# A change to a kernel

A Trainium2 kernel in Tile. Each change is traced through the code before it is run; then its result is given, and at the end why.

## The inputs

The reference program's inputs, by name, type and shape:

~~~text
x: float32 [16, 256, 320]
ctx_2048: float32 [16, 256, 512]
fside_S_0: float32 [256]
L0_xattn_Wq: float32 [320, 320]
L0_xattn_Wk: float32 [512, 320]
L0_xattn_Wv: float32 [512, 320]
L0_xattn_Wk_ip: float32 [512, 320]
L0_xattn_Wv_ip: float32 [512, 320]
L0_xattn_Wout: float32 [320, 320]
L0_xattn_bout: float32 [320]
L1_xattn_W_q: float32 [320, 320]
L1_xattn_W_k: float32 [512, 320]
L1_xattn_W_v: float32 [512, 320]
L1_xattn_W_k_ip: float32 [512, 320]
L1_xattn_W_v_ip: float32 [512, 320]
L1_xattn_W_out: float32 [320, 320]
L1_xattn_b_out: float32 [320]
~~~

## The kernel

This version passes the check below. Parts that the changes do not touch are left out, as marked.

~~~python
from contextlib import ExitStack
import concourse.bass as bass
import concourse.tile as tile
from concourse import mybir
from concourse.masks import make_identity
from concourse._compat import with_exitstack
F32 = mybir.dt.float32
FR = mybir.dt.float32r
AF = mybir.ActivationFunctionType
ALU = mybir.AluOpType
AX = mybir.AxisListType
PSUM = bass.MemoryType.PSUM
DRAM = bass.MemoryType.DRAM
B = 16
S = 256
H = 20
HP = 24
D = 16
CP = 384
E = 512
T0 = 77
NIP = 4
BI = B * NIP
T1 = S - NIP
DUP = S // 2 - NIP
SCALE = 0.25
EPS2 = 1e-24
NG = H // 4
# ... lines 29 to 34 stand in the diff
def RAMP(t):
    return t if t < -5 or t > 3 else (t + 5) * 0.375
PINNED = {getattr(mybir.EngineType, e) for e in ("PE",)}
BANKS = {"T": 2, "P": 1, "X": 3}
@with_exitstack
def xattn2(
    ctx: ExitStack,
    tc: tile.TileContext,
    xT_d: bass.AP,
    cT_d: bass.AP,
    cip_d: bass.AP,
    cipT_d: bass.AP,
    mk_d: bass.AP,
    wq0_d: bass.AP,
    wk0_d: bass.AP,
    wki0_d: bass.AP,
# ... lines 51 to 56 left out
    wki1_d: bass.AP,
# ... lines 58 to 65 left out
    out_d: bass.AP,
):
    nc = tc.nc
    f = lambda ap: ap.bitcast(F32)
    mm = nc.tensor.matmul
    def dma(out, in_):
        nc.sync.dma_start(*(f(ap) if ap.dtype == FR else ap for ap in (out, in_)))
    const = ctx.enter_context(tc.tile_pool(name="const", bufs=1))
    dram = ctx.enter_context(tc.tile_pool(name="dram", bufs=1, space=DRAM))
    ps = ctx.enter_context(tc.tile_pool(name="ps", bufs=2, space=PSUM))
    sb = ctx.enter_context(tc.tile_pool(name="sb", bufs=2))
    def bank(tag="X"):
# ... lines 78 to 84 stand in the diff
        size = 1
        for d in shape[1:]:
            size *= d
        if tag not in slots:
            slots[tag] = [0, dtype] + [const_tile([128, max(size, words.get(tag, 0))], f"{tag}_{i}", dtype) for i in range(bufs)]
        n, kind, *ring = slots[tag]
        assert kind == dtype and len(ring) == bufs, tag
        slots[tag][0] += 1
        t = ring[n % bufs][: shape[0], :size]
        names = "abcd"[: len(shape) - 1]
        if len(names) > 1:
            t = t.rearrange(f"p ({' '.join(names)}) -> p {' '.join(names)}", **dict(zip(names, shape[1:])))
# ... lines 97 to 103 stand in the diff
    make_identity(nc, ident)
    ident_r = const_tile([128, 128], "ident_r", FR)
    nc.scalar.copy(ident_r, ident)
    tmask = const_tile([128, 7], "tmask")
    dma(tmask, tmask_d)
    anchors = {}
    def queued(inst, *behind):
        for other in behind or [anchors.get(inst.ins.engine)]:
            if other is not None:
                tc.add_manual_dep(
                    inst.ins, other.ins.name, mybir.DependencyInfo(mybir.DependencyClass.NoSync, mybir.DependencyReason.DATA), reason="order"
                )
        return inst
    def anchor(inst):
        anchors[inst.ins.engine] = inst
# ... lines 119 to 126 stand in the diff
            if len(tags) > 1:
                new = () if i else range(len(parts))
            else:
                new = range(i + 1 if i else 0, min(i + 2, len(parts)))
            if i:
                halves(*ahead.pop(0), eng, wait)
            for j in new:
                src, hi, lo = parts[j]
                raw = buf(tags[j // 2 % len(tags)], [128, 512], bufs=2)
                shape = src.shape
                raw = raw[:, : shape[1]] if len(shape) == 2 else raw.rearrange("p (k n) -> p k n", k=shape[1])
                dma(raw, src)
                ahead.append((hi, lo, raw))
# ... lines 140 to 157 stand in the diff
            while sum(w[3] == tag for w in waiting) == rings[tag]:
                halves(*waiting.pop(0)[:3])
            raw = buf(tag, [128, 512], bufs=rings[tag])
            raw = raw[:, : src.shape[1]] if len(src.shape) == 2 else raw.rearrange("p (k n) -> p k n", k=src.shape[1])
            dma(raw, src)
            waiting.append((hi, lo, raw, tag))
        for w in waiting:
            halves(*w[:3])
    def prod(out, lhs, rhs, kt):
        terms = [(k, a, b) for k in range(kt) for a, b in ((0, 0), (0, 1), (1, 0))]
        first = last = None
        for i, (k, a, b) in enumerate(terms):
# ... lines 170 to 175 stand in the diff
            src = cT_d[:, b * S : (b + n) * S].rearrange("(k p) t -> p k t", p=128)[:, k : k + 3 - n]
            ct = buf("cta" if n == 1 or k < 2 else "ctb", [128, 2, 512], FR, bufs=SIZES["CTA" if n == 1 or k < 2 else "CTB"], name="ct")
            split = lambda t: t.rearrange("p (k t) -> p k t", t=n * S)
            parts.append((src, split(ct[:, 0]), split(ct[:, 1])))
            tiles.append(ct)
        yield from in_turn(parts, wait, "rawc raw" if b == 2 and n == 2 else "rawc", nc.gpsimd if wait and b != 2 else nc.vector)
        if n == 2:
            return lambda s, k: tiles[k][:, s].rearrange("p (b t) -> p b t", b=2)
        return lambda s, k: tiles[k // 2][:, s, (k % 2) * S : (k % 2 + 1) * S]
# ... lines 185 to 211 stand in the diff
        + [(rows(wvi0_d, k), wvit[k // 2][:, 0, k % 2], wvit[k // 2][:, 1, k % 2], ("rawc", "raw")[k % 2]) for k in range(4)],
# ... lines 213 to 219 stand in the diff
    dma(ind0, ind0_d)
    ind0r = buf("mt", [8, S], FR, name="ind0r")[:2]
    nc.scalar.copy(ind0r, ind0)
    for i in range(SIZES["NR"]):
        nc.gpsimd.memset(f(ks[i]), 0.0)
        nc.gpsimd.memset(f(qs[i]), 0.0)
        dma(ks[i][XROW + T0 : KS0], ind0r.unsqueeze(1).to_broadcast([2, 4, S]))
    V0W, V1W = 17, 22
    vr = [buf("vr", [128, 3, H * V0W + 16], bufs=3) for i in range(3)]
    vcols = lambda v, w: v[:, :, : H * w].rearrange("p t (h e) -> p t h e", e=w)
    for v in vr:
        nc.gpsimd.memset(v, 0.0)
        for t in range(2):
            nc.vector.tensor_scalar_add(
                vcols(v, V0W)[:, t, :, 16], vcols(v, V0W)[:, t, :, 16], tmask[:, t : t + 1]
            )
        nc.vector.memset(vcols(v, V0W)[:, 2, :, 16], 1.0)
    mk = const_tile([128, 8], "mk")
    bo = const_tile([128, 2, 3], "bo")
    zone = const_tile([128, 32], "zone")
# ... lines 240 to 252 stand in the diff
            tiles = context(2 * c, 2, 0.25)
            yield next(tiles)
            get("v0", 2 * c - 1)
# ... lines 256 to 290 stand in the diff
        yield
    def values0_(b):
        ct, i = ct0[b // 2], b % 2
        V = vr[(b + 2) % 3]
        for t, (w,), lo, sc in ((0, wv0, 0, tmask[:, 0:1]), (1, wvi0, 0, tmask[:, 1:2]), (2, wvi0, 128, 1.0)):
            vp = bank()[:, :320]
            prod(vp, lambda s, k: ct(s, k)[:, i, lo : lo + 128], lambda s, k: w(s, k), 4)
            nc.scalar.activation(
                vcols(V, V0W)[:, t, :, 0:16], vp.rearrange("p (h d) -> p h d", d=D), AF.Copy, scale=sc
            )
            yield
        return V
    def tokens0(b):
        ct, i = ct0[b // 2], b % 2
        M = buf("M", [T0, 2, S], FR, bufs=SIZES["M"])
        nc.gpsimd.memset(f(M[:, :, :T0]), 0.0)
        gp = bank()
        lo = 64
        prod(gp[:T0, : S - lo], lambda s, k: ct(s, k)[:, i, :T0], lambda s, k: ct(s, k)[:, i, lo:S], 4)
        src = gp[:T0, T0 - lo : S - lo]
        nc.scalar.activation(M[:, 0, T0:], src, AF.Copy, scale=0.5)
        nc.vector.scalar_tensor_tensor(M[:, 1, T0:], src, 0.5, f(M[:, 0, T0:]), op0=ALU.mult, op1=ALU.subtract)
        yield
        return M
    w1, v1t, gmt = {}, [], []
    def weights1():
        cipn = buf("rawc", [128, 512], bufs=2, name="cipn")[:BI]
        dma(cipn, cip_d)
        hop = w1["hop"] = dram.tile([128, CP], F32, name="hop")
        dma(hop, bmask_d)
        yield
        sq = buf("rawc", [128, 512], bufs=2, name="sq")[:BI]
        nc.vector.tensor_mul(sq, cipn, cipn)
        nrm = rn[:BI, 0:1]
        nc.vector.tensor_reduce(nrm, sq, axis=AX.X, op=ALU.add)
        yield
        nc.vector.tensor_scalar_max(nrm, nrm, EPS2)
        nc.gpsimd.memset(rn[:BI, 1:2], -0.5)
        nc.gpsimd.tensor_tensor(nrm, nrm, rn[:BI, 1:2], op=ALU.pow)
        yield
        dg = buf("rawc", [128, 512], bufs=2, name="dg")[:BI]
        nc.vector.memset(dg[:, BI : BI + 128], 1.0)
        nc.vector.tensor_scalar_mul(dg[:, :BI], ident[:BI, :BI], nrm)
        yield
        rp = bank()
        mm(rp[:, :BI], dg[:, BI : BI + 128], dg[:, :BI], start=True, stop=True)
        nc.vector.tensor_copy(rn, rp[:, :BI])
        cip = w1["cip"] = buf("kst", [128, 2, 4, BI], FR, bufs=SIZES["KST"], name="cip")
        raw = buf("rawc", [128, 4, BI], bufs=2, name="cipT")
        dma(raw, cipT_d.rearrange("(k p) n -> p k n", p=128))
        yield
        halves(cip[:, 0], cip[:, 1], raw, nc.vector, True)
# ... lines 343 to 353 stand in the diff
        cip = w1["cip"]
        wv = w1["wv"] = buf("wC", [128, 2, 4, H * D + NIP], FR)
        parts = [(wv1_d[k * 128 : (k + 1) * 128], wv[:, 0, k, : H * D], wv[:, 1, k, : H * D]) for k in range(4)]
        yield from in_turn(parts, 0.3, "rawc")
        wvi1 = yield from weights_by_column(wvi1_d, 0.3, "rawc")
        vip = buf("rawc", [128, 512], bufs=2, name="vip")[:BI, :CP]
        for m in range(3):
            ms = slice(m * 128, m * 128 + 128)
            vp = bank()[:BI, :128]
            prod(vp, lambda s, k: cip[:, s, k], lambda s, k: wvi1(s, k, ms), 4)
            nc.vector.tensor_copy(vip[:, ms], vp)
            yield
        ind1 = buf("M", [2, 2, S], FR, bufs=SIZES["M"], name="ind")
        nc.scalar.activation(ind1, ident[:2, :2].unsqueeze(2).to_broadcast([2, 2, S]), AF.Copy, scale=-1.0)
        w1["ind"] = ind1
        w1["bmask"] = f(buf("kb", [128, CP], FR, name="bmask"))
        dma(w1["bmask"], w1["hop"])
        dma(vipd, vip)
        for i in range(2):
# ... lines 373 to 375 left out
            nc.vector.tensor_scalar_add(vcols(v, V1W)[:, 1, :, 16], vcols(v, V1W)[:, 1, :, 16], tmask[:, 2:3])
            v1t.append(v)
        yield
    def weights2():
        wq.append((yield from weights(wq1_d, "wE", tmask[:, 3:4], 0.3, "rawc")))
    def weights4(l):
        wo.append((yield from weights((wo0_d, wo1_d)[l], "wF", tmask[:, 4:5], (0.1, 0.3)[l], "rawc")))
    def weights3():
        gm = buf("vr", [128, 3 * (H * V0W + 16)], FR, bufs=3, name="gm")
        gm = gm[:, : 7 * 128].rearrange("p (g n) -> p g n", n=128)
        nc.gpsimd.memset(f(gm), 0.0)
        gmt.append(gm)
        yield
        if len(gmt) == 2:
            one, two = [buf("rs", [128, 2 * S], bufs=2, name="one") for i in range(2)]
            w1["vb"], w1["mhalf"] = one[:, :CP], one[:, CP : CP + NG * 8]
            w1["pT"], w1["pip"] = two[:, :S], two[:, S:].rearrange("p (f c) -> p f c", c=32)
            nc.vector.memset(w1["mhalf"], -0.5)
            nc.gpsimd.memset(w1["pip"], 0.0)
    ct1, doubled = {}, {}
# ... lines 396 to 408 stand in the diff
        wv = w1["wv"]
        two = [buf("tph", [128, 2, S], FR, bufs=2, name="two") for i in range(2)]
        twice = doubled[b] = lambda k: two[k // 2][:, k % 2, :T1]
        for k in range(4):
            nc.gpsimd.tensor_copy(wv[:, :, k, H * D :], f(ct(slice(None), k)[:, :, T1:]))
        for k in range(4):
            nc.scalar.activation(twice(k), f(ct(1, k)[:, :T1]), AF.Copy, scale=2.0)
        yield
    def tokens1(b):
        ct = ct1[b]
        V, G, wv = v1t[b % 2], gmt[b % 2], w1["wv"]
        vc = vcols(V, V1W)
        tm = tmask[:, 2:3]
        twice = doubled[b]
        rnb = rn[:, 4 * b : 4 * b + 4].unsqueeze(1).to_broadcast([128, H, NIP])
        for t, lo, sc in ((0, 0, 1.0), (1, DUP, tm)):
            vp = bank()[:, : H * D + NIP]
            prod(vp, lambda s, k: ct(s, k)[:, lo : lo + 128], lambda s, k: wv[:, s, k], 4)
            nc.scalar.activation(
                vc[:, t, :, 0:16], vp[:, : H * D].rearrange("p (h d) -> p h d", d=D), AF.Copy, scale=sc
            )
            ip = vp[:, H * D :].unsqueeze(1).to_broadcast([128, H, NIP])
# ... lines 431 to 435 left out
        for t, lo in ((0, 0), (1, DUP)):
# ... lines 437 to 440 left out
            if t == 0:
                across = buf("sp", [128, 128], bufs=2, name="across")
                nc.gpsimd.memset(across[:, :4], 0.0)
                nc.scalar.copy(G[:, 0, :], g[:, 0:128])
                nc.scalar.copy(G[:, 1, 4:], g[:, 128:T1])
                nc.vector.tensor_sub(G[:, 4, :], g[:, 0:128], f(G[:, 0, :]))
                nc.vector.tensor_sub(across[:, 4:], g[:, 128:T1], f(G[:, 1, 4:]))
            else:
                nc.scalar.activation(G[:, 2, :], g[:, 0:128], AF.Copy, scale=tm)
                nc.scalar.activation(G[:, 3, 4:], g[:, 128:T1], AF.Copy, scale=tm)
# ... lines 451 to 453 left out
                nc.vector.scalar_tensor_tensor(
                    G[:, 6, 4:], g[:, 128:T1], tm, f(G[:, 3, 4:]), op0=ALU.mult, op1=ALU.subtract
# ... lines 456 to 458 left out
                nc.vector.tensor_add(G[:, 5, :], g[:, S : S + 128], f(G[:, 5, :]))
            yield
        return V, G
    def split(src, neg, eng, tag):
        hl = buf(tag, [128, 5, S], FR)
        order = queued if tag == "hq" else lambda inst: inst
        order(nc.scalar.copy(hl[:, 0:3], src))
        order(eng.tensor_sub(hl[:, 3:5], src[:, 0:2], f(hl[:, 0:2])))
        order(nc.vector.scalar_tensor_tensor(hl[:, 2], f(hl[:, 2]), neg, src[:, 2], op0=ALU.mult, op1=ALU.add))
        return hl
    def project(l, w, a, evac):
# ... lines 470 to 491 stand in the diff
        return x
    def queries0(b):
        x = x0 if b == 0 else load(xT_d[b], "xq")
        yield
        xs = split(x, tmask[:, 5:6], nc.gpsimd if b else nc.vector, "hq")
        yield
# ... lines 498 to 504 stand in the diff
        tps = []
        for t in range(2):
            sf = bank()
            for k in range(3):
                qt = lambda h: qh[:, h, k, t * 128 : (t + 1) * 128]
                for h in range(2):
                    mm(sf[:, : 2 * NT].rearrange("p (s n) -> p s n", s=2), qt(h), kt[:, k], start=k + h == 0, stop=k + h == 3)
            sp = buf("sp", [128, T0], bufs=2)
            nc.scalar.copy(sp, sf[:, NT : NT + T0])
            nc.vector.tensor_add(sp, sp, sf[:, :T0])
            mz = buf("mx", [128, 2], bufs=2)
            mx, zs = mz[:, 0:1], mz[:, 1:2]
            nc.vector.tensor_reduce(mx, sp, axis=AX.X, op=ALU.max)
            nc.vector.tensor_scalar_mul(mx, mx, -SCALE)
            tps.append((sp, mx, sp, zs))
            yield
        for sp, mx, tp, zs in tps:
            nc.scalar.activation(tp, sp, AF.Exp, bias=mx, scale=SCALE, accum_out=zs)
        yield
        for sp, mx, tp, zs in tps:
# ... lines 525 to 527 left out
        tpp = bank()
        for t in range(2):
            nc.tensor.transpose(tpp[:T0, t * 128 : (t + 1) * 128], tps[t][2], ident)
        tph = buf("tph", [T0, 2, S], FR, bufs=2)
        nc.scalar.copy(tph[:, 0], tpp[:T0, :S])
        nc.vector.tensor_sub(tph[:, 1], tpp[:T0, :S], f(tph[:, 0]))
        yield
        rs = buf("rs", [128, 2, S], bufs=2)
        rp = bank().rearrange("p (t q) -> p t q", t=2)
        for t in range(2):
            mm(rp[:, t], mh[:, 0, t * 128 : (t + 1) * 128], tph[:, 1], start=True, stop=False)
            mm(rp[:, t], mh[:, 1, t * 128 : (t + 1) * 128], tph[:, 0], start=False, stop=True)
        nc.scalar.activation(rs, rp, AF.Exp, scale=SCALE)
        yield
        return qd, tph, rs, mh
    QK, P, W, R = {}, {}, {}, {}
# ... lines 544 to 555 stand in the diff
                    dma(Q[XROW : XROW + T0], tph[:, 0:1].to_broadcast([T0, 4, S]))
                else:
                    dma(K[XROW : XROW + T0, :, T0:], mh[:, 0:1, T0:].to_broadcast([T0, 4, S - T0]))
    def stacks1(k):
        b, g = divmod(k - NS, NG)
        n = 2 * SIZES["NR"]
        i = ((NS - SIZES["NR"]) % SIZES["NR"]) * 2 + (k - NS) % n
        Q, K = QK[k] = [x[i // 2 % SIZES["NR"]][:, 2 * (i % 2) : 2 * (i % 2) + 2] for x in (qs, ks)]
        get("k1", b)
# ... lines 565 to 575 stand in the diff
        if t == 0:
            maxes[k] = buf("mn", [128, 2, 4, 2], FR, bufs=2)
        mn = maxes[k]
        sp = scores()
        for h in range(4):
            mm(sp[:, h], Q[: XROW + T0, h, t * 128 : (t + 1) * 128], K[: XROW + T0, h], start=True, stop=True)
        nc.vector.tensor_reduce(mn[:, t, :, 0], sp[:, :, :T0], axis=AX.X, op=ALU.max)
        anchor(nc.vector.tensor_reduce(mn[:, t, :, 1], sp[:, :, T0:], axis=AX.X, op=ALU.max))
    def maxima0(k, queue=nc.scalar):
        Q, mn = QK[k][0], maxes[k]
        mp = bank()
        for t in range(2):
            mm(mp[:8, t * 128 : (t + 1) * 128], mn[:, t].rearrange("p h a -> p (h a)"), ident_r, start=True, stop=True)
        mt = buf("mt", [8, S], FR)
        nc.scalar.copy(mt, mp[:8, :S])
        for h in range(4):
            issues[k] = queue.dma_start(f(Q[XROW + T0 : KS0, h]), f(mt[2 * h : 2 * h + 2]))
    def turned0(k, t):
        rs = get("s0", k // NG)[2]
        Q, K = QK[k]
        for p in range(2):
            if t == 0:
                P[k, p] = buf("P", [128, 2, 2, S], bufs=SIZES["NP"])
        st = [bank("T").rearrange("p (h t) -> p h t", h=2) for p in range(2)]
# ... lines 600 to 608 left out
    def attend0(k):
        b, g = divmod(k, NG)
        v, pv = get("v0", b), bank("P")
# ... lines 612 to 638 left out
    def settle0(b, g, pv):
        hn = hsn
        nt = buf("nt", [128, 2, 8, 32], bufs=2)
        nc.vector.transpose(nt.rearrange("p a f c -> p (a f c)"), pv)
        rz = pv[:, :16].rearrange("p (a f) -> p a f", a=2)
        nc.vector.reciprocal(rz, nt[:, :, :, 16])
        nc.vector.tensor_mul(rz[:, 1], rz[:, 1], mk)
        tmp = buf("tmp", [128, 2, 8, 16], bufs=2)
        nc.vector.tensor_mul(tmp, nt[:, :, :, 0:16], rz.unsqueeze(3).to_broadcast([128, 2, 8, 16]))
        nc.gpsimd.tensor_add(hn[:, g // 2, :, g % 2], tmp[:, 0], tmp[:, 1])
        if g == NG - 1:
            nc.gpsimd.tensor_copy(hn[:, 2, :, 1], hn[:, 2, :, 0])
            later(0.45, lambda: gather(0, b))
    def gather(l, b):
        n = l * B + b - 1
        while n >= 0 and ("taken", n) not in results:
            step((f"c{n // B}", n % B))
        hT = buf("hT", [128, 3, S])
        for p in range(3):
            nc.vector.transpose(hT[:, p], hsn[:, p].rearrange("p f r d -> p (f r d)"))
        results["gathered", l, b] = hT
        return hT
    def finish(l, b, hT, resid, extra=None):
        if extra is not None:
            yield from extra(hT)
        if l:
            yield
        hh = split(hT, tmask[:, 6:7], nc.vector, "ho")
        results["taken", l * B + b] = True
# ... lines 668 to 676 stand in the diff
    def image_scores(k, t, sp):
        b, g = divmod(k - NS, NG)
        if (g, t) == (0, 0):
            image[b] = buf("sq", [128, 2, 4, NG * NIP], bufs=2)
        sq = image[b]
        nc.vector.tensor_copy(sq[:, t, :, NIP * g : NIP * (g + 1)], sp[:, :, T1:S])
        if (g, t) == (NG - 1, 1):
            sd = dram.tile([128, 2, 4, NG * NIP], F32, tag="sd", name="sd", bufs=2)
            dma(sd, sq)
            later(0.6, lambda: image_out(b, sd))
    def image_out(b, sd):
# ... lines 688 to 694 stand in the diff
        if a:
            if t == 0:
                maxes[k + 2] = buf("mn", [128, 4, 4], FR, bufs=2)[:, :2]
            sp = scores()
        def turned():
            for j in range(2):
                for u in range(2):
                    rows = slice(64 * u, 64 * u + KS1)
                    mm(st[u][:, j], c[1][rows, j, lo : lo + 128], c[0][rows, j], start=True, stop=True)
        def plain():
            for j in range(2):
                for u in range(2):
                    rows = slice(64 * u, 64 * u + XROW)
                    mm(sp[:, 2 * u + j], a[0][rows, j, t * 128 : (t + 1) * 128], a[1][rows, j], start=True, stop=True)
            image_scores(k + 2, t, sp)
            anchor(nc.vector.tensor_reduce(maxes[k + 2][:, t], sp[:, :, :T1], axis=AX.X, op=ALU.max))
        if c:
            st = [bank("T").rearrange("p (h t) -> p h t", h=2) for u in range(2)]
            lo = (0, DUP)[t]
# ... lines 714 to 721 left out
    def maxima1(k):
        Q, mn = QK[k][0], maxes[k]
# ... lines 724 to 726 left out
        mt = buf("mt", [8, S], FR)[:4].unsqueeze(1)
        nc.scalar.copy(mt[:, 0], mp[:4, :S])
        for u in range(2):
            nc.scalar.dma_start(
                f(Q[64 * u + XROW : 64 * u + KS1]), f(mt[2 * u : 2 * u + 2].to_broadcast([2, 2, S]))
            )
    def rounded1(k, u):
        R[k, u] = buf("ctb", [128, 2, 2, S], FR, bufs=SIZES["CTB"], name="ph")
        W[k, u] = buf("wB", [128, 2, 2, S], bufs=SIZES["WB"], name="wt")
        for t in range(2):
            nc.scalar.activation(R[k, u][:, t], P[k, u][:, t], AF.Copy, scale=0.5)
            anchor(nc.gpsimd.tensor_sub(W[k, u][:, t], P[k, u][:, t], f(R[k, u][:, t])))
    blocks = (((0, 0), (2, 1), (4, 0), (5, 1)), ((1, 0), (3, 1), (6, 1)))
    def norm1(k, u, n):
        gm = get("t1", k // NG - B)[1]
        yp = bank().rearrange("p (h t) -> p h t", h=2)
        for i, (gb, kt) in enumerate(blocks[n]):
            mm(yp, gm[:, gb], R[k, u][:, kt], start=i == 0, stop=i == len(blocks[n]) - 1)
        nc.vector.tensor_mul(W[k, u][:, n], yp, W[k, u][:, n])
    def attend1(k):
        pv = bank("P")
        ours, before = k < 2 * NS, k > NS
        if ours:
            b, g = divmod(k - NS, NG)
            v = get("t1", b)[0]
            for n in range(2):
                for s in range(4):
                    h = V1W * (4 * g + s)
# ... lines 755 to 768 stand in the diff
        mine = k < 2 * NS
        yield lambda: both1(k, 0)
        yield lambda: (attend0 if k == NS else attend1)(k - 1)
        yield lambda: both1(k, 1)
        yield lambda: maxima(k + 1)
        if last:
            yield lambda: norm1(last, 0, 0)
        yield 0.33
        if last:
            yield lambda: norm1(last, 0, 1)
        if mine:
            yield lambda: rounded1(k, 0)
        yield lambda: stacks(k + LEAD)
        if last:
            yield lambda: norm1(last, 1, 0)
        yield 0.67
        if last:
            yield lambda: norm1(last, 1, 1)
# ... lines 787 to 790 left out
    def settle1(k, pv):
        hn = hsn
        b, g = divmod(k - NS, NG)
# ... lines 794 to 812 left out
    def image_softmax(b, lo=0, hi=NG):
        gs, n = slice(lo, hi), hi - lo
        nt, si = norms[b][:, gs], image[b]
# ... lines 816 to 867 left out
    def open1(b):
# ... lines 869 to 873 left out
        qh, qd = yield from queries(1, xs)
        return qd
    results, tasks, clock, delayed = {}, {}, [-99.0], []
    def task(key, times, make, *needs):
        tasks[key] = [times, 0, make, needs, len(tasks)]
# ... lines 879 to 890 left out
    def get(*key):
        while key not in results:
            step(key)
        return results[key]
# ... lines 895 to 913 left out
    FIRST = {"k0": [-1, 0.2, 0.6, 0.6, 1, 1.2, 1.6, 1.6, 2, 2.2, 2.6], "s0": [-1, -1, -1, -1, -1, 0.2, 0.6]}
    for c in range(B // 2):
        n, k = 10 * c, [("k0", c)] if c else []
        task(("k0", c), FIRST["k0"] if c == 1 else shifted(n, -14.4, -13.3, -13, -12.4, -12, -11.4, -10.8, -9.8, -9.4, -8.8, -8.4), (lambda c=c: keys0(c)) if c else keys_first,
             *([("w4", 0)] if c > 1 else []))
        task(("q0", 2 * c), shifted(n, -11.8, -11, -10, -9, -8), lambda b=2 * c: queries0(b))
        task(("q0", 2 * c + 1), shifted(n, -4.4, -4, -3, -2.8, -2), lambda b=2 * c + 1: queries0(b))
        task(("m0t", 2 * c), shifted(n, -7.4), lambda b=2 * c: tokens0(b), *k)
        task(("m0t", 2 * c + 1), shifted(n, -4.8), lambda b=2 * c + 1: tokens0(b), *k)
        task(("v0", 2 * c), shifted(n, -7, -5.4, -5), lambda b=2 * c: values0_(b), *k)
        task(("v0", 2 * c + 1), shifted(n, -4, -3.8, -3.4), lambda b=2 * c + 1: values0_(b), *k)
        for b, t in ((2 * c, (-7.4, -6.4, -6, -5.4, -5, -4.4, -3.4)), (2 * c + 1, (-2.4, -1.8, -1.4, -1, -0.8, 0, 1.2))):
            task(("s0", b), FIRST["s0"] if b == 1 else shifted(n, *t), lambda b=b: semantic0(b), ("q0", b), ("m0t", b))
            task(("c0", b), shifted(5 * b, *((6, 7.6, 8, 8.2) if b % 2 == 0 else (6, 7.2, 8.2, 9.2) if b < B - 1 else (7, 7.67, 8, 8.67))), lambda b=b: close0(b), ("gathered", 0, b), ("w4", 0))
    for b in range(B):
        n = NS + 5 * b
        task(("k1", b), shifted(n, -7, -6.67, -6.33, -5.67, -5, -4.67), lambda b=b: keys1(b), ("w2",), *([("t1", b - 1)] if b else []), *([("w4", 1)] if b > 2 else []))
        task(("t1", b), shifted(n, -3.67, -3, -2.67, -2.33, -2), lambda b=b: tokens1(b), ("k1", b), ("w3", b % 2))
        task(("o1", b), shifted(n, -7.67, -7, -6.67, -5.33, -4.33, -4), lambda b=b: open1(b), ("w7",), ("c0", b), *([("o1", b - 1)] if b else []))
        task(("i1", b), shifted(n, 6.67, 6.67, 6.67, 7.33, 7.33, 7.67, 7.67, 8, 8.33), lambda b=b: image_softmax(b, NG - 1 if b == B - 1 else 0), ("gathered", 1, b), ("taken", B + b - 1), *([("i1a",)] if b == B - 1 else []))
        task(("c1", b), shifted(n + (1.67 if b > B - 3 else 0), 8.67, 8.67, 8.67, 8.67, 9, 10, 11.67, 13), lambda b=b: close1(b), ("i1", b), ("w4", 1))
    task(("i1a",), [2 * NS + 0.1], lambda: image_softmax(B - 1, 0, NG - 1), ("i1", B - 2))
# ... lines 936 to 942 stand in the diff
        task(("w3", i), [NS - 4 + 5 * i], weights3)
    task(("w4", 0), [2.6, 2.8, 3, 3.2], lambda: weights4(0), ("k0", 1))
    task(("w4", 1), spread(NS + 4, 0.33, 4), lambda: weights4(1), ("c0", B - 1))
    def stacks(k):
        if 0 <= k < 2 * NS:
            (stacks0 if k < NS else stacks1)(k)
    def ahead(k, t):
        if k < NS:
            score0(k, t)
        else:
            both1(k - 2, t)
# ... lines 954 to 956 left out
    def begin():
        parts = lambda *keys: [step(key) for key in keys if key in tasks]
        k0, q0, s0, m0, q1 = ("k0", 0), ("q0", 0), ("s0", 0), ("m0t", 0), ("q0", 1)
        parts(k0, k0, k0, q0, q0, q1, q0, q0, q0)
        get(*q0)
        get(*m0)
        parts(s0, s0, s0, s0, s0)
        stacks0(0, "M")
        stacks0(1, "M")
        parts(k0, k0, k0, s0, q1, q1, q1, q1)
# ... lines 967 to 1070 left out
~~~

## The check

Each version is built for the chip and then run in the instruction-level simulator with its race detector on. The run must end, and the outputs must be finite and agree with the reference within bounds. A version can fail by a data race, a semaphore race, a deadlock, NaN or inf, wrong values, a read of memory that it has not written, or a refusal by the build. The simulator fills memory that was never written with NaN and refuses most reads of bytes that still belong to an earlier tile. Tile gives a tile its slot at its first write; tiles of one tag take their slots in the order in which the code first writes them, while other ready work may be reordered; a deadlock over slots is found when the kernel is built. The race detector takes semaphore waits and drains, with what follows from them, as order. Queue order serves between TensorE's matmuls and transposes, except in the row-tile case below; on another engine it does not order a compute instruction's write after an earlier compute instruction's read, whatever the distance. It also counts as data races, when nothing orders them, two engines on one PSUM bank and 32-partition quadrant, reads included; two matmuls from different row tiles of one tiling mode into one bank and quadrant; and two Pool instructions in which different Q7 cores both read or both write the same 16 partitions, the cores being counted from each operand's start partition. A wait on an engine's compute instruction covers its earlier compute instructions. Most reads of SBUF or PSUM bytes last written under another tensor's name are refused, padding included.

## Change 1, to the kernel above

~~~diff
--- before.py
+++ after.py
@@ -29,6 +29,7 @@
 KS0 = 127
 KS1 = 50
 XROW = 48
+CH = H * D
 SIZES = dict(RAW=2, KST=2, NP=4, NR=4, CTA=2, CTB=2, WB=4, M=2)
 NS = B * NG
 LEAD = 4
@@ -78,7 +79,7 @@
         return ps.tile([128, 512], F32, tag=tag, name=tag, bufs=BANKS[tag])
     def scores():
         return ps.tile([128, 1024], F32, tag="S", name="S", bufs=1).rearrange("p (h t) -> p h t", h=4)
-    words, slots = {"ctb": 1024, "cta": 1024, "raw": 512, "rawc": 512, "kb": 1152, "si": 256, "sp": 128, "wC": 2 * 4 * (H * D + NIP), "mt": S, "mx": 2, "tmp": (NG + 1) * 48, "kst": 4 * S, "rs": 2 * S, "P": 4 * S}, {}
+    words, slots = {"ctb": 1024, "cta": 1024, "raw": 512, "rawc": 512, "both": 2 * (S - T0), "kb": 936, "si": 256, "sp": 128, "wC": 2 * 4 * (H * D + NIP), "mt": S, "mx": 2, "tmp": (NG + 1) * 48, "kst": 4 * S, "rs": 2 * S, "P": 4 * S}, {}
     def buf(tag, shape, dtype=F32, bufs=1, name=None):
         if tag in ("wB", "wD", "vr", "raw"):
             return sb.tile(shape, dtype, tag=tag, name=name or tag, bufs=bufs)
@@ -97,7 +98,7 @@
         return t
     def const_tile(shape, tag, dtype=F32):
         return const.tile(shape, dtype, tag=tag, name=tag)
-    kd = [dram.tile([B // 2, 3, CP, 2, S], F32, name="kd0"), dram.tile([B, 3, CP, 1, S], F32, name="kd1")]
+    kd = [dram.tile([B // 2, 3, CH, 2, S], F32, name="kd0"), dram.tile([B, 3, CH, 1, S], F32, name="kd1")]
     vipd = dram.tile([BI, CP], F32, name="vipd")
     x1d = dram.tile([B, CP, S], F32, name="x1d")
     ident = const_tile([128, 128], "ident")
@@ -119,8 +120,27 @@
         return inst
     def halves(hi, lo, src, eng=nc.vector, loaded=False):
         order = queued if loaded else lambda inst: inst
+        if len(hi.shape) != len(src.shape):
+            src = src.rearrange("p (d h) -> p d h", d=D)[:, :, :H]
         order(nc.scalar.copy(hi, src))
-        order(eng.tensor_sub(lo, src, f(hi)))
+        for to, *at in lo if isinstance(lo, list) else [(lo,)]:
+            at = (slice(None), *at)
+            order(eng.tensor_sub(to, src[at], f(hi)[at]))
+    def rounded(w, heads=True):
+        hi, last, lo = w[:, :CH], w[:, CH : CH + 64], w[:, CH + 64 :]
+        if not heads:
+            return hi, [(lo[:, :256], slice(0, 256)), (last, slice(256, CH))]
+        view = lambda t: t.rearrange("p (d h) -> p d h", h=H)
+        return view(hi), [
+            (view(lo), slice(0, 13)),
+            (last[:, :4], 12, slice(16, H)),
+            (view(last[:, 4:]), slice(13, D)),
+        ]
+    def columns(s, m):
+        at = m * 128 if not s else CH + 64 + m * 128
+        return slice(at, at + 128)
+    def rows(w, k):
+        return w[k * 128 : (k + 1) * 128]
     def in_turn(parts, wait, tag="raw", eng=nc.vector):
         ahead, parts, tags = [], list(parts), tag.split()
         for i in range(len(parts) + 1):
@@ -140,18 +160,23 @@
             if wait:
                 yield
     def weights(w_d, tag, half=None, wait=0, raw="raw"):
-        rows, n = w_d.shape
-        kt = rows // 128
-        w = buf(tag, [128, 2, kt, n], FR)
-        yield from in_turn([(w_d[k * 128 : (k + 1) * 128], w[:, 0, k], w[:, 1, k]) for k in range(kt)], wait, raw)
+        n = w_d.shape[1]
+        kt = w_d.shape[0] // 128
+        w = buf(tag, [128, kt, 2 * CH + 4], FR)
+        heads = tag != "wF"
+        yield from in_turn([(rows(w_d, k)[:, : n if heads else CH], *rounded(w[:, k], heads)) for k in range(kt)], wait, raw)
         if half is not None:
-            nc.vector.tensor_scalar_mul(w[:, 1, 2], f(w[:, 1, 2]), half)
-        return lambda s, k, m=slice(None): w[:, s, k, m]
+            nc.vector.tensor_scalar_mul(w[:, 2, CH : 2 * CH], f(w[:, 2, CH : 2 * CH]), half)
+        return lambda s, k, m: w[:, k, columns(s, m)]
     def weights_by_column(w_d, wait=0, raw="raw"):
         parts = [buf("wB", [128, 2, 4, 128], FR, bufs=SIZES["WB"]) for m in range(3)]
         src = w_d.rearrange("(k p) n -> p k n", p=128)
         yield from in_turn([(src[:, :, m * 128 : (m + 1) * 128], w[:, 0], w[:, 1]) for m, w in enumerate(parts)], wait, raw)
         return lambda s, k, m: parts[m.start // 128][:, s, k]
+    def weights_by_row(w_d, wait=0, raw="raw"):
+        parts = [buf("wB", [128, 2 * CH + 4], FR, bufs=SIZES["WB"]) for k in range(4)]
+        yield from in_turn([(rows(w_d, k), *rounded(w)) for k, w in enumerate(parts)], wait, raw)
+        return lambda s, k, m: parts[k][:, columns(s, m)]
     def all_halves(jobs, rings):
         waiting = []
         for src, hi, lo, tag in jobs:
@@ -170,6 +195,21 @@
             last = mm(out, lhs(a, k), rhs(b, k), start=i == 0, stop=i == len(terms) - 1)
             first = first or last
         return first, last
+    def prod_m(out, w, m, rhs, kt):
+        if m < 2:
+            prod(out, lambda s, k: w(s, k, m), rhs, kt)
+            return out
+        for i in range(2 * kt):
+            mm(out, w(0, i // 2, 2), rhs(i % 2, i // 2), start=i == 0, stop=i == 2 * kt - 1)
+        return out
+    def evacuate(hi, lo, out, m):
+        if m < 2:
+            return halves(hi, lo, out)
+        hi, lo = hi[:64], lo[:64]
+        both = buf("both", list(hi.shape), bufs=2)
+        nc.scalar.copy(both, out[64:])
+        nc.vector.tensor_add(both, out[:64], both)
+        halves(hi, lo, both)
     def context(b, n, wait=0):
         tiles, parts = [], []
         for k in range(0, 4, 3 - n):
@@ -185,27 +225,25 @@
     ct = [buf(t, [128, 2, 512], FR, bufs=2, name="ct") for t in ("cta", "cta", "ctb", "ctb")]
     ctx0 = [(cT_d[k * 128 : (k + 1) * 128, : 2 * S], ct[k][:, 0], ct[k][:, 1]) for k in range(4)]
     ct0 = {0: lambda s, k, tiles=ct: tiles[k][:, s].rearrange("p (b t) -> p b t", b=2)}
-    wkt = buf("wA", [128, 2, 4, CP], FR)
-    wk0 = lambda s, k, m=slice(None): wkt[:, s, k, m]
-    wqt = buf("wE", [128, 2, 3, CP], FR)
-    wkit = [buf("wB", [128, 2, 4, 128], FR, bufs=SIZES["WB"]) for m in range(3)]
-    wki0 = lambda s, k, m: wkit[m.start // 128][:, s, k]
-    rows = lambda w, k: w[k * 128 : (k + 1) * 128]
+    wkt = buf("wA", [128, 4, 2 * CH + 4], FR)
+    wk0 = lambda s, k, m: wkt[:, k, columns(s, m)]
+    wqt = buf("wE", [128, 3, 2 * CH + 4], FR)
+    wkit = [buf("wB", [128, 2 * CH + 4], FR, bufs=SIZES["WB"]) for k in range(4)]
+    wki0 = lambda s, k, m: wkit[k][:, columns(s, m)]
     RINGS = {"P": SIZES["NP"], "raw": SIZES["RAW"], "rawc": 2}
     all_halves(
         [job for k in range(4) for job in (
-            (*ctx0[k], ("rawc", "raw")[k // 2]), (rows(wk0_d, k), wkt[:, 0, k], wkt[:, 1, k], "P"))],
+            (*ctx0[k], ("rawc", "raw")[k // 2]), (rows(wk0_d, k), *rounded(wkt[:, k]), "P"))],
         RINGS,
     )
     x0 = buf("xq", [128, 3, S])
     dma(x0, xT_d[0].rearrange("(k p) t -> p k t", p=128))
-    wki_src = wki0_d.rearrange("(k p) n -> p k n", p=128)
     all_halves(
-        [(rows(wq0_d, k), wqt[:, 0, k], wqt[:, 1, k], ("rawc", "raw")[k // 2]) for k in range(3)]
-        + [(wki_src[:, :, m * 128 : (m + 1) * 128], w[:, 0], w[:, 1], "P") for m, w in enumerate(wkit)],
+        [(rows(wq0_d, k), *rounded(wqt[:, k]), ("rawc", "raw")[k // 2]) for k in range(3)]
+        + [(rows(wki0_d, k), *rounded(w), "P") for k, w in enumerate(wkit)],
         RINGS,
     )
-    nc.vector.tensor_scalar_mul(wqt[:, 1, 2], f(wqt[:, 1, 2]), tmask[:, 3:4])
+    nc.vector.tensor_scalar_mul(wqt[:, 2, CH : 2 * CH], f(wqt[:, 2, CH : 2 * CH]), tmask[:, 3:4])
     wvt, wvit = buf("wC", [128, 2, 4, 320], FR), [buf("wD", [128, 2, 2, 320], FR, bufs=2) for j in range(2)]
     all_halves(
         [(rows(wv0_d, k), wvt[:, 0, k], wvt[:, 1, k], ("rawc", "raw")[k % 2]) for k in range(4)]
@@ -213,7 +251,7 @@
         RINGS,
     )
     wv0, wvi0 = [lambda s, k: wvt[:, s, k]], [lambda s, k: wvit[k // 2][:, s, k % 2]]
-    wq, wo = [lambda s, k, m=slice(None): wqt[:, s, k, m]], []
+    wq, wo = [lambda s, k, m: wqt[:, k, columns(s, m)]], []
     qs = [const_tile([128, 4, S], f"qs{i}", FR) for i in range(SIZES["NR"])]
     ks = [const_tile([128, 4, S], f"ks{i}", FR) for i in range(SIZES["NR"])]
     ind0 = buf("raw", [128, 512], bufs=SIZES["RAW"], name="ind0")[:2, :S]
@@ -240,13 +278,15 @@
     nc.vector.memset(zone, 0.0)
     nc.vector.memset(zone[:, 21:22], 1.0)
     hsn = const_tile([128, 3, 8, 2, 16], "hsn")
+    nc.gpsimd.memset(f(buf("q", [128, 2, 3, S], FR))[64:, :, 2], 0.0)
     rn = const_tile([128, BI], "rn")
     kip = const_tile([128, 2, 3, BI], "kip", FR)
     def keys_out(d, m, kst, b=slice(None)):
-        rows = slice(m * 128, (m + 1) * 128)
+        rows = slice(m * 128, min(m * 128 + 128, CH))
+        n = rows.stop - rows.start
         for r, s in ((slice(0, 2), 0), (slice(2, 3), 1)):
-            src = kst[:, s, b].rearrange("p b t -> p (b t)").unsqueeze(1)
-            dma(d[r, rows, b].rearrange("r p b t -> p r (b t)"), src.to_broadcast([128, r.stop - r.start, src.shape[2]]))
+            src = kst[:n, s, b].rearrange("p b t -> p (b t)").unsqueeze(1)
+            dma(d[r, rows, b].rearrange("r p b t -> p r (b t)"), src.to_broadcast([n, r.stop - r.start, src.shape[2]]))
     kts = {}
     def keys0(c):
         if c not in ct0:
@@ -256,35 +296,35 @@
             get("m0t", 2 * c - 1)
             ct0[c] = yield from tiles
         ct = ct0[c]
-        kt = kts[c] = buf("kb", [128, 3, 2, 2, 96], FR, name="kt")
+        kt = kts[c] = buf("kb", [128, 3, 2, 2, T0 + 1], FR, name="kt")
         for m in range(3):
-            ms = slice(m * 128, (m + 1) * 128)
             kst = buf("kst", [128, 2, 2, S], FR, bufs=SIZES["KST"])
-            for w, lo, hi, a, z in ((wk0, 0, 96, 0, T0), (wki0, T0 - 1, S, T0, S)):
+            for w, lo, hi, a, z in ((wk0, 0, T0 + 1, 0, T0), (wki0, T0 - 1, S, T0, S)):
                 kp = bank()[:, : 2 * (hi - lo)].rearrange("p (b t) -> p b t", b=2)
-                prod(kp, lambda s, k: w(s, k, ms), lambda s, k: ct(s, k)[:, :, lo:hi], 4)
-                halves(kst[:, 0, :, a:z], kst[:, 1, :, a:z], kp[:, :, a - lo : z - lo])
+                prod_m(kp, w, m, lambda s, k: ct(s, k)[:, :, lo:hi], 4)
+                n = 64 if m == 2 else 128
+                evacuate(kst[:, 0, :, a:z], kst[:, 1, :, a:z], kp[:, :, a - lo : z - lo], m)
                 if a:
                     keys_out(kd[0][c], m, kst)
                 else:
-                    nc.gpsimd.tensor_copy(kt[:, m, :, :, :T0], f(kst[:, :, :, :T0]))
+                    nc.gpsimd.tensor_copy(kt[:n, m, :, :, :T0], f(kst[:n, :, :, :T0]))
                 yield
     def keys_first():
         ct = ct0[0]
         kst = [buf("kst", [128, 2, 2, S], FR, bufs=SIZES["KST"]) for i in range(2)]
         kst.append(buf("ho", [128, 5 * S], FR)[:, : 4 * S].rearrange("p (s b t) -> p s b t", s=2, b=2))
-        kt = kts[0] = buf("kb", [128, 3, 2, 2, 96], FR, name="kt")
+        kt = kts[0] = buf("kb", [128, 3, 2, 2, T0 + 1], FR, name="kt")
         nc.gpsimd.memset(f(kt), 0.0)
-        for w, lo, hi, a, z in ((wk0, 0, 96, 0, T0), (wki0, T0 - 1, S, T0, S)):
+        for w, lo, hi, a, z in ((wk0, 0, T0 + 1, 0, T0), (wki0, T0 - 1, S, T0, S)):
             for m in range(3):
-                ms = slice(m * 128, (m + 1) * 128)
                 kp = bank()[:, : 2 * (hi - lo)].rearrange("p (b t) -> p b t", b=2)
-                prod(kp, lambda s, k: w(s, k, ms), lambda s, k: ct(s, k)[:, :, lo:hi], 4)
-                halves(kst[m][:, 0, :, a:z], kst[m][:, 1, :, a:z], kp[:, :, a - lo : z - lo])
+                prod_m(kp, w, m, lambda s, k: ct(s, k)[:, :, lo:hi], 4)
+                n = 64 if m == 2 else 128
+                evacuate(kst[m][:, 0, :, a:z], kst[m][:, 1, :, a:z], kp[:, :, a - lo : z - lo], m)
                 if a:
                     keys_out(kd[0][0], m, kst[m], slice(0, 1))
                 else:
-                    nc.gpsimd.tensor_copy(kt[:, m, :, :, :T0], f(kst[m][:, :, :, :T0]))
+                    nc.gpsimd.tensor_copy(kt[:n, m, :, :, :T0], f(kst[m][:n, :, :, :T0]))
                 yield
         for m in range(3):
             keys_out(kd[0][0], m, kst[m], slice(1, 2))
@@ -343,11 +383,10 @@
         yield
     def weights7():
         cip = w1["cip"]
-        wki1 = yield from weights_by_column(wki1_d, 0.3, "rawc")
+        wki1 = yield from weights_by_row(wki1_d, 0.3, "rawc")
         for m in range(3):
-            kp = bank()[:, :BI]
-            prod(kp, lambda s, k: wki1(s, k, slice(m * 128, m * 128 + 128)), lambda s, k: cip[:, s, k], 4)
-            halves(kip[:, 0, m], kip[:, 1, m], kp)
+            kp = prod_m(bank()[:, :BI], wki1, m, lambda s, k: cip[:, s, k], 4)
+            evacuate(kip[:, 0, m], kip[:, 1, m], kp, m)
             yield
         w1["k"] = yield from weights(wk1_d, "wA", None, 0.3, "rawc")
     def weights6():
@@ -396,13 +435,12 @@
     def keys1(b):
         ct = ct1[b] = yield from context(b, 1, 0.3)
         for m in range(3):
-            ms = slice(m * 128, (m + 1) * 128)
             kst = buf("kst", [128, 2, 2, S], FR, bufs=SIZES["KST"]).rearrange("p s b t -> p (s b t)")
             kst = kst[:, : 2 * S].rearrange("p (s b t) -> p s b t", s=2, b=1)
-            kp = bank()[:, :T1]
-            prod(kp, lambda s, k: w1["k"](s, k, ms), lambda s, k: ct(s, k)[:, :T1], 4)
-            halves(kst[:, 0, 0, :T1], kst[:, 1, 0, :T1], kp)
-            nc.gpsimd.tensor_copy(kst[:, :, 0, T1:], f(kip[:, :, m, 4 * b : 4 * b + 4]))
+            kp = prod_m(bank()[:, :T1], w1["k"], m, lambda s, k: ct(s, k)[:, :T1], 4)
+            n = 64 if m == 2 else 128
+            evacuate(kst[:, 0, 0, :T1], kst[:, 1, 0, :T1], kp, m)
+            nc.gpsimd.tensor_copy(kst[:n, :, 0, T1:], f(kip[:n, :, m, 4 * b : 4 * b + 4]))
             keys_out(kd[1][b], m, kst)
             if m < 2:
                 yield
@@ -470,22 +508,33 @@
         terms = [(s, k, t) for k in range(2) for s, t in ((0, k), (0, 3 + k), (1, k))] + [(0, 2, 2), (1, 2, 2)]
         for m in range(3):
             pp = bank()[:, :S]
-            for i, (s, k, t) in enumerate(terms):
-                mm(pp, w(s, k, slice(m * 128, (m + 1) * 128)), a[:, t], start=i == 0, stop=i == len(terms) - 1)
+            if m < 2:
+                for i, (s, k, t) in enumerate(terms):
+                    mm(pp, w(s, k, m), a[:, t], start=i == 0, stop=i == len(terms) - 1)
+            else:
+                for t in (0, 3, 1, 4, 2):
+                    mm(pp, w(0, t % 3, 2), a[:, t], start=t == 0, stop=t == 2)
             evac(m, pp)
             yield
     def queries(l, a):
         qh = buf("q", [128, 2, 3, S], FR)
         def evac(m, pp):
-            nc.scalar.copy(qh[:, 0, m], pp)
-            nc.vector.tensor_sub(qh[:, 1, m], pp, f(qh[:, 0, m]))
-        yield from project(l, wq[l], a, evac)
-        qd = dram.tile([3, CP, S], F32, tag=f"qd{l}", name=f"qd{l}", bufs=2)
+            evacuate(qh[:, 0, m], qh[:, 1, m], pp, m)
+        qd = dram.tile([3, CH, S], F32, tag=f"qd{l}", name=f"qd{l}", bufs=2)
+        steps = project(l, wq[l], a, evac)
+        for m in range(2):
+            next(steps)
+            yield
         for r, s in ((0, 0), (1, 1), (2, 0)):
-            dma(qd[r].rearrange("(m p) t -> p m t", p=128), qh[:, s])
+            dma(qd[r, :256].rearrange("(m p) t -> p m t", p=128), qh[:, s, :2])
+        next(steps)
+        for r, s in ((slice(0, 3, 2), 0), (slice(1, 2), 1)):
+            to = qd[r, 256:].rearrange("r p t -> p r t")
+            dma(to, qh[:64, s, 2].unsqueeze(1).to_broadcast(list(to.shape)))
+        yield
         return qh, qd
-    def stack_rows(d):
-        return d.rearrange("r (d h) t -> (r d) h t", h=HP)
+    def stack_rows(d, g):
+        return d[:, :CH].rearrange("r (d h) t -> (r d) h t", h=H)[:, 4 * g : 4 * g + 4]
     def load(src, tag):
         x = buf(tag, [128, 3, S])
         dma(x, src.rearrange("(k p) t -> p k t", p=128))
@@ -498,7 +547,7 @@
         return (yield from queries(0, xs))
     def semantic0(b):
         qh, qd = get("q0", b)
-        NT = 96
+        NT = T0 + 1
         kt = kts[b // 2][:, :, :, b % 2]
         yield
         mh = get("m0t", b)
@@ -544,12 +593,11 @@
     def stacks0(k, parts="KQTM"):
         b, g = divmod(k, NG)
         Q, K = QK[k] = qs[k % SIZES["NR"]], ks[k % SIZES["NR"]]
-        hs = slice(4 * g, 4 * g + 4)
         for part in parts:
             if part == "K":
-                dma(K[0:XROW], stack_rows(kd[0][b // 2][:, :, b % 2])[:, hs])
+                dma(K[0:XROW], stack_rows(kd[0][b // 2][:, :, b % 2], g))
             elif part == "Q":
-                dma(Q[0:XROW], stack_rows(get("q0", b)[1])[:, hs])
+                dma(Q[0:XROW], stack_rows(get("q0", b)[1], g))
             elif g < SIZES["NR"]:
                 tph, mh = get("s0", b)[1::2] if part == "T" else (None, get("m0t", b))
                 if part == "T":
@@ -565,11 +613,11 @@
         qd = get("o1", b)
         for u in range(2):
             rows = slice(64 * u, 64 * u + XROW)
-            hs = slice(4 * g + u, 4 * g + u + 3, 2)
+            hs = slice(2 * u, 2 * u + 2)
             if k - NS < n:
                 dma(K[64 * u + XROW : 64 * u + KS1], w1["ind"])
-            dma(K[rows], stack_rows(kd[1][b][:, :, 0])[:, hs])
-            dma(Q[rows], stack_rows(qd)[:, hs])
+            dma(K[rows], stack_rows(kd[1][b][:, :, 0], g)[:, hs])
+            dma(Q[rows], stack_rows(qd, g)[:, hs])
     maxes, issues = {}, {}
     def score0(k, t):
         Q, K = QK[k]
@@ -668,9 +716,14 @@
         yield
         y = resid
         def evac(m, pp):
+            n = 128 if m < 2 else 64
             nc.vector.scalar_tensor_tensor(
-                y[:, m], pp, bo[:, l, m : m + 1], resid[:, m], op0=ALU.add, op1=ALU.add
+                y[:n, m], pp[:n], bo[:n, l, m : m + 1], resid[:n, m], op0=ALU.add, op1=ALU.add
             )
+            if m == 2:
+                nc.vector.tensor_add(y[:64, 2], y[:64, 2], pp[64:])
+                if l == 0:
+                    nc.scalar.copy(y[64:, 2], y[:64, 2])
         yield from project(l, wo[l], hh, evac)
         return y
     image = {}
@@ -688,7 +741,7 @@
         si = image[b] = buf("si", [128, 8, NG * NIP], bufs=3)
         for s in range(4):
             for u in range(2):
-                dma(si[32 * s : 32 * s + 32, 4 * u : 4 * u + 4], sd[:, u, 2 * (s % 2) + s // 2].rearrange("(a r) x -> r a x", r=32))
+                dma(si[32 * s : 32 * s + 32, 4 * u : 4 * u + 4], sd[:, u, s].rearrange("(a r) x -> r a x", r=32))
     def both1(k, t):
         a = k + 2 < 2 * NS and QK[k + 2]
         c = NS <= k < 2 * NS and QK[k]
@@ -755,14 +808,14 @@
                     mm(
                         pv[32 * s : 32 * s + 32, :S],
                         v[:, n, h : h + 32],
-                        P[k, s % 2][:, n, s // 2],
+                        P[k, s // 2][:, n, s % 2],
                         start=n == 0,
                         stop=n == 1 and not before,
                     )
         if before:
             for n in range(2):
                 for s in range(4):
-                    mm(pv[32 * s : 32 * s + 32, :S], zone, W[k - 1, s % 2][:, n, s // 2], start=n == 0 and not ours, stop=n == 1)
+                    mm(pv[32 * s : 32 * s + 32, :S], zone, W[k - 1, s // 2][:, n, s % 2], start=n == 0 and not ours, stop=n == 1)
         settle1(k, pv)
     def slot1(k):
         last = k - 1 if NS < k <= 2 * NS else None
@@ -936,7 +989,7 @@
     spread = lambda t, d, n: [t + d * i for i in range(n)]
     thirds = lambda n, t: [t + i // 3 + (0.2, 0.6, 1.0)[i % 3] for i in range(n)]
     task(("w1",), [58.2] + thirds(6, 59), weights1)
-    task(("w7",), thirds(13, 62), weights7, ("w1",), ("k0", B // 2 - 1))
+    task(("w7",), thirds(14, 62), weights7, ("w1",), ("k0", B // 2 - 1))
     task(("w6",), thirds(13, 67), weights6, ("w7",), *[(x, c) for c in range(B) for x in ("v0", "m0t")])
     task(("w2",), [71.6, 72, 72.2, 72.6, 73], weights2, ("q0", B - 1), ("w6",))
     for i in range(2):
~~~

### Trace

1. Hunks in order.
- `CH` = 320.
- `words`: new tag "both" (358 words), "kb" 1152→936.
- `kd` rows 384→320.
- `halves` takes a list for `lo` and a (d h) view of `src`; new `rounded`, `columns`; `rows` moves up as a def.
- `weights`: tile [128, kt, 644]; new `weights_by_row` (four "wB" tiles).
- New `prod_m`, `evacuate` (tag "both", PSUM "X").
- `wkt`, `wqt`, `wkit` in the 644 layout; scaling of columns 320:640.
- New Pool memset on "q"[64:, :, 2]; `keys_out` with n rows.
- `keys0`, `keys_first`: 96→78 columns, m=2 on 64 partitions.
- `weights7`, `keys1`: the same.
- `project`, `queries`, `stack_rows`: m=2 path, `qd` in two parts.
- `NT` = 78; `stacks0`, `stacks1` head slices.
- `finish` evac; `image_out` and `attend1` head order; w7 steps 13→14.

2. Layout from `rounded`. `hi` = columns 0:320, `last` = 320:384, `lo` = 384:644 (260 = 13×20). With heads, `view(lo)` receives d 0..12, flat 0..259. `last[:, :4]` receives `src[:, 12, 16:20]`, flat 256..259. `view(last[:, 4:])` is 60 = 3×20, d 13..15, flat 260..319. All 644 columns are written. `columns(0, m)`: 0:128, 128:256, 256:384. `columns(1, m)`: 384:512, 512:640. The block 256:384 is hi of channels 256..319 followed by lo of the same channels. Without heads ("wF"), 640:644 stay unwritten, and `columns(1, 2)` is never called because both m=2 paths use s=0 only. The scaling touches 320:640, all written. The `src` rearrange needs a 384-column source in (d h) order with h=24, as the old `stack_rows` with `HP` implies; the raw view is [128, 384] in a 512-word slot, and 384/16 = 24.

3. `prod_m`, m=2, kt=4: i=0..7 gives `w(0, i//2, 2)` against `rhs(i%2, i//2)`, start at 0, stop at 7. Partitions 0:64 collect hi·(hi+lo) and 64:128 collect lo·(hi+lo). Their sum is the product plus a lo·lo term. Widths: 2×78 = 156 and 2×(256−76) = 360 columns, under 512.

4. `evacuate`, m=2. `nc.scalar.copy(both, out[64:])` reads PSUM quadrants 2, 3 and writes SBUF partitions 0:64. `tensor_add(both, out[:64], both)` has one PSUM input and one SBUF input, both from partition 0. Sizes: 2×77 = 154, 2×179 = 358, 252, 256, 64, all within 358. Is the ring slot ordered? Each access is to one const tile, and Tile tracks the write after the previous `halves` reads. ScalarE and VectorE read one bank in different quadrants, and the add waits on the copy through `both`. The Trainium skill (VectorE: DVE Perf Modes) states that the back end compares start partitions of SBUF inputs; here only one input is in SBUF. Whether a ScalarE copy may move partitions 64:128 to 0:64, the Trainium skill does not say; it stays a build risk.

5. Partitions 64:128 at m=2. `qh[64:, :, 2]` is no longer written by `evacuate`, yet `semantic0` reads `qh[:, h, 2, ...]` on 128 partitions. Who writes it? The memset on `buf("q", ...)`: bufs=1, the same const tile, zeroed once; `f(...)` bitcasts the view before slicing. `kt[64:, 2]` and `kt[..., 77]` are zeroed by the memset in `keys_first`, 3×2×2×78 = 936 words, equal to "kb". `keys0` takes the same single slot and writes only `[:n, m, :, :, :T0]`, so the zeros persist. `bmask` overwrites 384 words of "kb" in `weights6`; its timing against the last `semantic0` is unchanged by the diff, at step 67 and later against s0 of b=15 near 70−2.4. Is `kts[7]` still read then? Task w6 has 13 steps from 67, and the `bmask` DMA falls in its last step near 71; s0(15) reads `kt` in steps at 68.2 and 68.6. The read is traced first. The memset's Pool neighbours write `vr` (all partitions) earlier; it writes from start partition 64 on another tensor, bytes disjoint. The check counts cores from each operand's start partition for the same 16 partitions; Pool queue neighbours on different tensors could trip it, but the preceding `qs`/`ks`/`vr` memsets write partitions 64..127 with cores 4..7, whereas this one counts cores 0..3 for partitions 64..127. Are they ordered? Nothing in the data links "q" to `vr`. Whether the rule needs the same bytes or only the same partitions, the check's wording names partitions only, and whether Tile adds a wait for it is not printed. This is a possible race, early in the run. It is the only Pool operand in the printed lines that starts off partition 0.

6. `semantic0` with NT=78: `kt[:, k]` is [128, 2, 78], output 156 columns, even width for float32r. `sf[:, 78:155]` is the lo half, `sf[:, :77]` the hi half. Consistent.

7. `keys_out`, m=2: rows 256:320, n=64, `kst[:64]`. All 320 rows of `kd` get written. `stack_rows`: `d[:, :CH]` merges (r d); r stride in `qd` is 320×S = 16×20×S, so the merge is regular; in `kd[0][..][:, :, b%2]` r stride 320×512, d stride 20×512: regular. In `keys1`, `kip[:64, :, 2]` is written by `evacuate` in `weights7`.

8. `queries`: two `next` with yields, DMAs for rows :256, a third `next`, DMAs for rows 256:320, one yield: three yields as before. `slice(0, 3, 2)` gives r=0, 2 from hi, r=1 from lo, matching the first loop. `qd` is fully written.

9. `project`, m=2: t = 0, 3, 1, 4, 2 gives k = 0, 0, 1, 1, 2; start at t=0, stop at t=2. Tile t=2 packs hi and lo of the input, with lo weights masked by `half`; columns 320:384 carry that scaling, so the lo block matches the old (1, 2, 2) term.

10. `finish`. Layer 0: `y[:64, 2]` = pp[:64] + bias + resid, then + `pp[64:]`, one PSUM input starting at 64 and one SBUF input at 0. The old lower partitions held duplicated output channels (input to the packed `split`); the copy `y[64:, 2] ← y[:64, 2]` restores that duplication, on disjoint partitions. The resid for layer 1 and the output DMA are in lines left out. `y[64:, 2]` at l=1 keeps loaded resid, finite.

11. Head order in layer 1. Row tile u, column j now holds head 4g+2u+j. `sp[:, 2u+j]` is therefore head s directly, so `sd[:, u, s]`. `P[k, u][:, n, j]` with u = s//2, j = s%2 matches `v` head 4g+s. `maxima1` sends `mt[2u:2u+2]` to tile u, index 2u+j, unchanged in structure. Banks: `sp[:, 0:2]` bank 0 for u=0, `sp[:, 2:4]` bank 1 for u=1, unchanged.

12. Slots. "wB" has 4: `wkit` now holds all four until k0(7) ends; w7 needs ("k0", 7), then takes four. `wvi1` in w6 takes three after w7's products. No cycle. w7 yields: `in_turn` with 4 parts yields 5, three for m, 5 for `wk1`: 13, one more than before, matching 13→14. "P" raw ring holds 384 in 1024 words; four wki jobs in 4 slots. Space: "both" adds 2864 bytes; wA drops 3072→2576 words, wE and wF 2304→1932 each, kb 216 words: net smaller.

13. Weighing. No certain fault appears in the printed lines: every moved read has a writer, the indices agree, and space shrinks. Possible faults, in order met: a build refusal of a partition-shifted operand (steps 4, 10), then a Pool core race on the new memset (step 5), then accuracy. The riskiest new data access is the 128-partition read of `qh[:, h, 2]`, closed by `nc.gpsimd.memset(f(buf("q", ...))[64:, :, 2], 0.0)`. The forecast is a pass, with moderate confidence.

Verdict before the run: it passes the check (chance of passing: 62 in 100).

### Result

The version passed the check.

## Why change 1 passed

A near version read memory that it had not written, or went out of bounds:

~~~text
RuntimeError: Attempt to read data for sbuf tensor wF_0_1020 (id: 82) accessed memory that's partially uninitialized
~~~

From that version to this one:

~~~diff
--- before.py
+++ after.py
@@ -167,5 +167,5 @@
         yield from in_turn([(rows(w_d, k)[:, : n if heads else CH], *rounded(w[:, k], heads)) for k in range(kt)], wait, raw)
         if half is not None:
-            nc.vector.tensor_scalar_mul(w[:, 2, CH:], f(w[:, 2, CH:]), half)
+            nc.vector.tensor_scalar_mul(w[:, 2, CH : 2 * CH], f(w[:, 2, CH : 2 * CH]), half)
         return lambda s, k, m: w[:, k, columns(s, m)]
     def weights_by_column(w_d, wait=0, raw="raw"):
@@ -244,5 +244,5 @@
         RINGS,
     )
-    nc.vector.tensor_scalar_mul(wqt[:, 2, CH:], f(wqt[:, 2, CH:]), tmask[:, 3:4])
+    nc.vector.tensor_scalar_mul(wqt[:, 2, CH : 2 * CH], f(wqt[:, 2, CH : 2 * CH]), tmask[:, 3:4])
     wvt, wvit = buf("wC", [128, 2, 4, 320], FR), [buf("wD", [128, 2, 2, 320], FR, bufs=2) for j in range(2)]
     all_halves(
~~~

The tightest place is the 644-column weight row when `heads` is false, which is tag "wF". There `rounded` returns `hi` (columns 0:320), `lo[:, :256]` (384:640) and `last` (320:384). `lo` is 260 wide, so columns 640:644 of `w[:, k]` get no writer. The rule comes from the check and the message: most reads of bytes never written are refused, this one included.

The line that keeps it right is `nc.vector.tensor_scalar_mul(w[:, 2, CH : 2 * CH], f(w[:, 2, CH : 2 * CH]), half)`, which reads 320:640 only. The near version read `w[:, 2, CH:]`, that is 320:644. `weights4` calls `weights` with "wF" and `half` = `tmask[:, 4:5]`, so that read took in the four unwritten columns, and the message names `wF_0_1020`. It names no instruction, but this line is the only difference between the versions that touches "wF".

The matching edit on `wqt` was not needed for this fault: with heads, `view(lo)` fills all 260 columns. The matmuls stay clear as well, since `columns(1, m)` ends at 640 for m=1 and both m=2 paths use s=0. In the kernel before the change the row had no spare columns, so scaling all of `w[:, 1, 2]` was safe. No version was run on a chip.

The trace in hindsight. Step 2 decided it: "640:644 stay unwritten" for "wF", and the scaling stops at 640. The weighing ranked the `qh` read above it.

Step 12's count of 13 holds: `if wait: yield` stands in the `for i in range(len(parts) + 1):` loop of `in_turn`, so a call with 4 parts yields five times, and `weights7` yields 5 + 3 + 5 times.

Step 5 timed `bmask` through left-out `shifted` and scheduler lines; step 10 inferred duplicated channels from unseen inputs. The run settles, for build and simulator only, the partition-shifted operands (steps 4, 10) and the Pool memset from partition 64, where no race was reported.

To carry over. When a repacked tile is sized for its widest layout and one caller fills fewer columns, list the written columns per caller and check every open-ended slice such as `CH:` against the narrowest fill.
